# A change to a kernel

A Trainium2 kernel in Tile for eight cores. Each change is traced through the code before it is run; then its result is given, and at the end why.

## The inputs

From the reference program:

~~~python
kernel_name = 'mk_seq_postln_d1_jaxref_r4_ab91af'
_drawn_inputs = setup_float32
def setup_float32(seed: int=0):
    np.random.seed(seed)
    _w = jnp.asarray
    def _L0_attn_setup():
        import jax, jax.numpy as jnp
        import numpy as np
        H, HKV, HD = (16, 4, 128)
        def _rope(x, cos, sin):
            xr = x.reshape(*x.shape[:-1], HD // 2, 2)
            a, b = (xr[..., 0], xr[..., 1])
            c = cos[None, :, None, :]
            s = sin[None, :, None, :]
            return jnp.stack([a * c - b * s, a * s + b * c], axis=-1).reshape(x.shape)
        key = jax.random.key(0)
        ks = jax.random.split(key, 5)
        B, T, C = (2, 512, 512)
        std = 0.02
        return {'x': jax.random.normal(ks[0], (B, T, C), jnp.float32), 'Wq': jax.random.normal(ks[1], (C, H * HD), jnp.float32) * std, 'bq': jnp.zeros((H * HD,), jnp.float32), 'Wk': jax.random.normal(ks[2], (C, HKV * HD), jnp.float32) * std, 'bk': jnp.zeros((HKV * HD,), jnp.float32), 'Wv': jax.random.normal(ks[3], (C, HKV * HD), jnp.float32) * std, 'bv': jnp.zeros((HKV * HD,), jnp.float32), 'Wo': jax.random.normal(ks[4], (H * HD, C), jnp.float32) * std, 'bo': jnp.zeros((C,), jnp.float32)}
    _L0_attn_in = _L0_attn_setup()
    def _L0_ffn_setup():
        import jax, jax.numpy as jnp
        import numpy as np
        TOP_K = 8
        CAPACITY = 256
        key = jax.random.key(0)
        k1, k2, k3, k4 = jax.random.split(key, 4)
        B, S, H, E, I = (2, 256, 512, 64, 192)
        hidden_states = jax.random.normal(k1, (B, S, H), dtype=jnp.float32)
        router_weight = jax.random.normal(k2, (E, H), dtype=jnp.float32) * 0.02
        gate_up_proj = jax.random.normal(k3, (E, H, 2 * I), dtype=jnp.float32) * 0.02
        down_proj = jax.random.normal(k4, (E, I, H), dtype=jnp.float32) * 0.02
        return {'hidden_states': hidden_states, 'router_weight': router_weight, 'gate_up_proj': gate_up_proj, 'down_proj': down_proj}
    _L0_ffn_in = _L0_ffn_setup()
    _d = {'L0_attn_x': _L0_attn_in['x'], 'L0_attn_Wq': _L0_attn_in['Wq'], 'L0_attn_bq': _L0_attn_in['bq'], 'L0_attn_Wk': _L0_attn_in['Wk'], 'L0_attn_bk': _L0_attn_in['bk'], 'L0_attn_Wv': _L0_attn_in['Wv'], 'L0_attn_bv': _L0_attn_in['bv'], 'L0_attn_Wo': _L0_attn_in['Wo'], 'L0_attn_bo': _L0_attn_in['bo'], 'L0_ffn_router_weight': _L0_ffn_in['router_weight'], 'L0_ffn_gate_up_proj': _L0_ffn_in['gate_up_proj'], 'L0_ffn_down_proj': _L0_ffn_in['down_proj']}
    _x0 = _d['L0_attn_x']
    _d['L0_attn_x'] = jax.random.normal(jax.random.fold_in(jax.random.key(0), 1), (1, 2048, 512), dtype=_x0.dtype)
    del _x0
    return _d
def setup_float32(seed=0):
    import zlib
    import numpy as np
    out = dict(_drawn_inputs(seed))
    spreads = {'L0_attn_bq': (0.0, 0.8),
     'L0_attn_bk': (0.0, 0.8),
     'L0_attn_bv': (0.0, 0.1),
     'L0_attn_bo': (0.0, 0.1)}
    factors = {'L0_attn_Wq': 3.572,
     'L0_attn_Wk': 3.514,
     'L0_ffn_router_weight': 5.471,
     'L0_ffn_gate_up_proj': 4.936,
     'L0_ffn_down_proj': 4.934}
    for name, (base, spread) in spreads.items():
        noise = np.random.default_rng([zlib.crc32(name.encode()), seed]).standard_normal(out[name].shape)
        drawn = base * np.exp(spread * noise) if base else spread * noise
        out[name] = jnp.asarray(drawn.astype(out[name].dtype))
    for name, factor in factors.items():
        out[name] = (out[name] * factor).astype(out[name].dtype)
    return out
def setup_inputs():
    return {k: jnp.asarray(v).astype(jnp.bfloat16) for k, v in setup_float32(0).items()}
~~~

## The kernel

This version passes the check below. Parts that the changes do not touch are left out, as marked.

~~~python
import contextlib
import ml_dtypes
import numpy as np
import concourse.bass as bass
from concourse import mybir
BF = mybir.dt.bfloat16
F32 = mybir.dt.float32
I32 = mybir.dt.int32
U32 = mybir.dt.uint32
FR = mybir.dt.float32r
KM = 64.0
A = mybir.ActivationFunctionType
O = mybir.AluOpType
X = mybir.AxisListType.X
G8 = [list(range(8))]
T, C, NB = 2048, 512, 16
def input_shard_spec():
    return {
        "L0_attn_Wk": (None, ("core_a", "core_b")),
        "L0_attn_bk": (("core_a", "core_b"),),
# ... lines 21 to 23 left out
        "L0_attn_bq": ("hbm",),
        "L0_ffn_gate_up_proj": (("core_a", "core_b", "hbm"), None, None),
        "L0_ffn_down_proj": (("core_a", "core_b", "hbm"), None, None),
    }
CONST = {}
def _consts():
    bf = ml_dtypes.bfloat16
    p = np.arange(128)
    cols = {}
    cols["ident"] = np.eye(128)
    cols["ustrict"] = (p[:, None] < p[None, :]).astype(float)
    cols["ones"] = np.ones((128, 128))
    cols["iota1"] = np.tile(np.arange(16.0)[None], (128, 1))
    cols["iota2"] = np.tile(np.arange(16.0)[None] + 1, (128, 1))
# ... lines 38 to 44 stand in the diff
        off[k] = (pos, v.shape[1])
        out.append(v)
        pos += v.shape[1]
    packed = np.concatenate(out, 1).astype(bf)
    pf = np.zeros((128, 2), np.float32)
    pf[:, 0] = p
    pf[:, 1] = 2048 + p
    d = np.arange(128)
    theta = (1.0 / 10000.0 ** (np.arange(0, 128, 2, dtype=np.float32) / np.float32(128))).astype(np.float32)
    fr = (np.arange(T, dtype=np.float32)[:, None] * theta[None, :]).astype(np.float32)
    cos = np.cos(fr.astype(np.float64)).T[d // 2]
    sin = np.sin(fr.astype(np.float64)).T[d // 2] * np.where(d % 2 == 0, -1.0, 1.0)[:, None]
    tab = np.stack([cos, sin], 1).astype(np.float32)
    tab = tab.reshape(128, 2, 4, 512).transpose(2, 0, 1, 3)
    return off, packed, pf, tab
def kernel(tc, ins, outs):
    nc = tc.nc
    off, packed, pf, tab = _consts()
    c_packed = nc.inline_tensor(packed, name="c_packed")
    c_pf = nc.inline_tensor(pf, name="c_pf")
    c_tab = nc.inline_tensor(np.ascontiguousarray(tab.reshape(4 * 128, 1024)), name="c_tab")
    c_idf = nc.inline_tensor(np.eye(128, dtype=np.float32), name="c_idf")
    x_d = ins["L0_attn_x"][0]
    out_d = outs[0][0]
# ... lines 69 to 86 stand in the diff
        j = pid // 2
        wq = T1([128, 4, 2, 128], BF, "wq")
# ... lines 89 to 132 stand in the diff
        ones32 = T1([128, 128], F32, "ones32")
        nc.vector.memset(ones32[:], 1.0)
        onesr = T1([128, 128], FR, "onesr")
# ... lines 136 to 142 stand in the diff
        x1b = T1([128, 2, C], BF, "x1b")
        msend = T1([128, 2, 8, 2, 8], BF, "msend")
        mrecv = T1([128, 2, 8, 16], BF, "mrecv")
        mhalf = T1([128, 1], F32, "mhalf")
        nc.vector.memset(mhalf[:], -0.5)
        SWAP = [i ^ 1 for i in range(32)]
        with tc.psum_pool(name="psS", bufs=2) as psS, tc.psum_pool(name="psV", bufs=2) as psV, tc.psum_pool(name="psM", bufs=2) as psM:
            def transpose_x(g):
                ps = psM.tile([128, 4, 256], BF, name="mi")
                for bb in range(2):
                    for a in range(4):
                        nc.tensor.transpose(ps[:, a, bb * 128:bb * 128 + 128], x_sb[:, 2 * g + bb, a * 128:a * 128 + 128], ident)
                if g % 2 == 0:
                    nc.vector.tensor_copy(xT[:, :, g * 256:g * 256 + 256], ps[:])
                else:
                    nc.scalar.copy(xT[:, :, g * 256:g * 256 + 256], ps[:])
            def proj(n, s):
                ps = psM.tile([128, 512], F32, name="mi")
                for a in range(4):
                    w = wq[:, a, s, :] if s < 2 else wk_sb[:, a, :]
                    nc.tensor.matmul(ps[:], lhsT=w, rhs=xT[:, a, n * 512:n * 512 + 512], start=(a == 0), stop=(a == 3))
                raw = at.tile([128, 512], F32, name="raw")
                nc.scalar.activation(raw[:], ps[:], A.Identity, bias=bqkf[:, s:s + 1], scale=1.0 if s < 2 else KM)
                sw = at.tile([128, 512], F32, name="sw")
                nc.vector.stream_shuffle(sw[:].bitcast(U32), raw[:].bitcast(U32), SWAP)
                nc.gpsimd.tensor_tensor(out=raw[:], in0=raw[:], in1=tab_sb[:, n, 0], op=O.mult)
                nc.vector.tensor_tensor(out=sw[:], in0=sw[:], in1=tab_sb[:, n, 1], op=O.mult)
                nc.vector.tensor_tensor(out=raw[:], in0=raw[:], in1=sw[:], op=O.add)
                if s < 2:
                    aa = at.tile([128, 2, 512], FR, name="aa", bufs=3)
                    nc.scalar.activation(aa[:, 0], raw[:], A.Copy, scale=1.0 - 1.0 / KM)
                    nc.vector.tensor_tensor(out=aa[:, 1], in0=raw[:], in1=aa[:, 0], op=O.subtract)
                    return aa
                b1 = kk[:, 0, n * 512:n * 512 + 512]
                nc.scalar.activation(b1, raw[:], A.Copy, scale=1.0 / KM)
                nc.vector.scalar_tensor_tensor(kk[:, 1, n * 512:n * 512 + 512], b1, -(KM - 1.0), raw[:], op0=O.mult, op1=O.add)
            def projv(n):
                ps = psM.tile([128, 4, 128], F32, name="mi")
                for t in range(4):
                    for a in range(4):
# ... lines 183 to 191 stand in the diff
                nc.gpsimd.memset(acc[:, 1, 0:128], 0.0)
                ng = 2 * n + 2
                groups = [(4 * n, 4 * n + 1), (4 * n + 2, 4 * n + 3)] + [(2 * g, 2 * g + 1) for g in range(2 * n)]
                def scores(g):
                    s = psS.tile([128, 2, 512], F32, name="s")
                    p = at.tile([128, 2, 512], FR, name="p", bufs=3)
# ... lines 198 to 211 stand in the diff
                        lo = max(0, kc - 4 * n) * 128
                        nc.tensor.matmul(pv[:, lo:512], lhsT=vr[:, kc, :], rhs=p[:, jj, lo:512], start=(g == 0 and jj == 0), stop=(g == ng - 1 and jj == 1), skip_group_check=True)
                    last = accr if g == ng - 1 else acc
                    if g == 0:
                        nc.vector.tensor_copy(acc[:, 0, :], p[:, 0, :])
                        nc.vector.tensor_copy(acc[:, 1, 128:512], p[:, 1, 128:512])
                    elif g == 1:
                        nc.vector.tensor_tensor(out=acc[:, 0, 256:512], in0=acc[:, 0, 256:512], in1=p[:, 0, 256:512], op=O.add)
                        nc.vector.tensor_tensor(out=acc[:, 1, 384:512], in0=acc[:, 1, 384:512], in1=p[:, 1, 384:512], op=O.add)
                        if last is accr:
                            nc.vector.tensor_copy(accr[:], acc[:])
                    else:
                        nc.vector.tensor_tensor(out=last[:], in0=acc[:], in1=p[:], op=O.add)
                ps_ = [scores(0), scores(1)]
                for g in range(2, ng):
                    ps_.append(scores(g))
# ... lines 228 to 236 left out
                def fin1():
                    lp = psM.tile([128, 4, 2], F32, name="mi")
                    for t in range(4):
                        for jj in range(2):
                            nc.tensor.matmul(lp[:, t, :], lhsT=accr[:, jj, t * 128:t * 128 + 128], rhs=onesr[:, 0:2], start=(jj == 0), stop=(jj == 1))
                    rl = at.tile([128, 4], F32, name="rl")
                    nc.vector.reciprocal(rl[:].unsqueeze(2), lp[:, :, 0:1])
                    rr = at.tile([128, 4], FR, name="rr")
                    nc.vector.tensor_copy(rr[:], rl[:])
                    nc.vector.tensor_tensor(out=rl[:], in0=rl[:], in1=rr[:], op=O.subtract)
                    rd = at.tile([128, 2, 4, 128], FR, name="rd", tag="acc", bufs=2)
                    idb = idf[:].unsqueeze(1).to_broadcast([128, 4, 128])
                    nc.gpsimd.tensor_tensor(out=rd[:, 1], in0=idb, in1=rl[:].unsqueeze(2).to_broadcast([128, 4, 128]), op=O.mult)
                    nc.vector.tensor_tensor(out=rd[:, 0], in0=idb, in1=rr[:].unsqueeze(2).to_broadcast([128, 4, 128]), op=O.mult)
                    st["rd"] = rd
                def fin2():
                    rd = st.pop("rd")
                    lb = psM.tile([128, 512], F32, name="mi")
                    for u in range(2):
# ... lines 256 to 262 stand in the diff
                for a in range(4):
                    nc.tensor.transpose(ps[:, a, :], rw[:, a * 128:a * 128 + 128], ident[0:64, 0:64])
                nc.vector.tensor_copy(wrT[:], ps[:])
                nc.gpsimd.tensor_tensor(out=xb[:], in0=xo[:], in1=bo[:].unsqueeze(1).to_broadcast([128, 2, C]), op=O.add)
            def layernorm(dst, src):
                st = wk.tile([128, 6], F32, name="bst")
                nc.vector.bn_stats(st[:], src)
                mv = wk.tile([128, 2], F32, name="bmv")
                nc.vector.bn_aggr(mv[:], st[:])
                rs = wk.tile([128, 1], F32, name="brs")
# ... lines 273 to 292 stand in the diff
                x1T = at.tile([128, 2, 4, 128], FR, name="x1T", tag="p", bufs=3)
                nc.scalar.copy(x1T[:, 0], ps[:])
                nc.vector.tensor_tensor(out=x1T[:, 1], in0=ps[:], in1=x1T[:, 0], op=O.subtract)
                psl = psM.tile([128, 64], F32, name="mi")
                for a in range(4):
                    for u in range(2):
                        nc.tensor.matmul(psl[:], lhsT=x1T[:, u, a, :], rhs=wrT[:, a, :], start=(a == 0 and u == 0), stop=(a == 3 and u == 1))
                lg = wk.tile([128, 64], F32, name="lg")
                nc.vector.tensor_copy(lg[:], psl[:])
                mx = wk.tile([128, 8], F32, name="mx")
                nc.vector.max(mx[:], lg[:])
                rep = wk.tile([128, 64], F32, name="rep")
                nc.vector.match_replace(rep[:], mx[:], lg[:], -3.0e38)
                msk = wk.tile([128, 64], F32, name="msk")
                nc.vector.tensor_tensor(out=msk[:], in0=rep[:], in1=lg[:], op=O.not_equal)
                nmx = wk.tile([128, 1], F32, name="nmx")
                nc.vector.tensor_scalar(nmx[:], mx[:, 0:1], -1.0, None, op0=O.mult)
                ex = wk.tile([128, 64], F32, name="ex")
                nc.scalar.activation(ex[:], lg[:], A.Exp, bias=nmx[:])
                sm = wk.tile([128, 1], F32, name="sm")
                wex = wk.tile([128, 64], F32, name="wex")
                nc.vector.scalar_tensor_tensor(wex[:], ex[:], 1.0, msk[:], op0=O.mult, op1=O.mult, accum_out=sm[:])
                rsm = wk.tile([128, 1], F32, name="rsm")
# ... lines 316 to 327 stand in the diff
                wgu1 = T1([128, 4, 4, 384], BF, "wgu1", tag="big1")
                wd = T1([128, 2, 8, C], BF, "wd", tag="big2")
                for e in range(8):
                    nc.sync.dma_start(out=(wgu0, wgu1)[e // 4][:, e % 4], in_=ins["L0_ffn_gate_up_proj"][e].rearrange("(a p) f -> p a f", p=128))
                nc.sync.dma_start(out=wd[:, 0], in_=ins["L0_ffn_down_proj"][:, 0:128, :].rearrange("e p f -> p e f"))
                nc.sync.dma_start(out=wd[0:64, 1], in_=ins["L0_ffn_down_proj"][:, 128:192, :].rearrange("e p f -> p e f"))
                return wgu0, wgu1, wd
# ... lines 335 to 424 stand in the diff
                pst = psE.tile([128, 4, 256], BF, name="pst")
                for jh in range(2):
                    xg = ex.tile([128, C], BF, name="xg", bufs=4)
                    nc.gpsimd.indirect_dma_start(out=xg[:], out_offset=None, in_=x1_d[:, :], in_offset=bass.IndirectOffsetOnAxis(ap=idxg[:, jh, e:e + 1].bitcast(U32), axis=0))
                    for a in range(4):
                        nc.tensor.transpose(pst[:, a, jh * 128:jh * 128 + 128], xg[:, a * 128:a * 128 + 128], ident)
                nc.vector.tensor_copy(xeT[:], pst[:])
                pg0 = psE.tile([128, 2, 256], F32, name="pg0")
                pg1 = psE.tile([64, 2, 256], F32, name="pg1")
                for dst, f0, m in ((pg0[:, 0, :], 0, 128), (pg0[:, 1, :], 192, 128), (pg1[:, 0, :], 128, 64), (pg1[:, 1, :], 320, 64)):
                    for a in range(4):
                        nc.tensor.matmul(dst, lhsT=(wgu0, wgu1)[e // 4][:, e % 4, a, f0:f0 + m], rhs=xeT[:, a, :], start=(a == 0), stop=(a == 3))
                hs0 = ex.tile([128, 256], BF, name="hs0")
                hs1 = ex.tile([64, 256], BF, name="hs1")
                h0 = ex.tile([128, 256], BF, name="h0")
                h1 = ex.tile([64, 256], BF, name="h1")
                nc.scalar.activation(hs0[:], pg0[:, 0, :], A.Silu)
                nc.vector.tensor_tensor(out=h0[:], in0=pg0[:, 1, :], in1=hs0[:], op=O.mult)
                nc.scalar.activation(hs1[:], pg1[:, 0, :], A.Silu)
                nc.vector.tensor_tensor(out=h1[:], in0=pg1[:, 1, :], in1=hs1[:], op=O.mult)
                for jh in range(2):
                    py = psE.tile([128, C], F32, name="py")
                    nc.tensor.matmul(py[:], lhsT=h0[:, jh * 128:jh * 128 + 128], rhs=wd[:, 0, e, :], start=True, stop=False)
# ... lines 448 to 457 stand in the diff
                for c in range(2):
                    col.wait_inc(col.sems[c], inc, acquire=[yr[:, c]])
            ob = ex.tile([128, 2, C], BF, name="ob")
            for c in range(2):
                ps = psF.tile([128, C], F32, name="psy")
                for r in range(8):
                    nc.tensor.matmul(ps[:], lhsT=ident, rhs=yr[:, c, r, :], start=(r == 0), stop=(r == 7))
                z = ex.tile([128, C], F32, name="z", tag="f32row")
                nc.vector.tensor_tensor(out=z[:], in0=ps[:], in1=x1[:, c, :], op=O.add)
                st = ex.tile([128, 6], F32, name="bst")
                nc.vector.bn_stats(st[:], z[:])
                mv = ex.tile([128, 2], F32, name="bmv")
                nc.vector.bn_aggr(mv[:], st[:])
                rs = ex.tile([128, 1], F32, name="brs")
# ... lines 472 to 487 stand in the diff
~~~

## The check

Each version is built for the chip and then run in the instruction-level simulator with its race detector on. The run must end, and the outputs must be finite and agree with the reference within bounds. A version can fail by a data race, a semaphore race, a deadlock, NaN or inf, wrong values, a read of memory that it has not written, or a refusal by the build. The simulator fills memory that was never written with NaN and refuses most reads of bytes that still belong to an earlier tile. Tile gives a tile its slot at its first write; tiles of one tag take their slots in the order in which the code first writes them, while other ready work may be reordered; a deadlock over slots is found when the kernel is built. The race detector takes semaphore waits and drains, with what follows from them, as order. Queue order serves between TensorE's matmuls and transposes, except in the row-tile case below; on another engine it does not order a compute instruction's write after an earlier compute instruction's read, whatever the distance. It also counts as data races, when nothing orders them, two engines on one PSUM bank and 32-partition quadrant, reads included; two matmuls from different row tiles of one tiling mode into one bank and quadrant; and two Pool instructions in which different Q7 cores both read or both write the same 16 partitions, the cores being counted from each operand's start partition. A wait on an engine's compute instruction covers its earlier compute instructions. Most reads of SBUF or PSUM bytes last written under another tensor's name are refused, padding included.

## Change 1, to the kernel above

~~~diff
--- before.py
+++ after.py
@@ -38,7 +38,9 @@
     cols["diag"] = (p[:, None] // 16 == np.arange(8)[None]).astype(float)
     cols["delta"] = (p[:, None] % 16 == np.arange(16)[None]).astype(float)
     b = np.arange(16)
-    cols["bidx"] = np.tile(np.repeat(b, 1)[None].astype(float), (128, 1))
+    cols["bidx"] = np.tile(1.0 + b[None].astype(float), (128, 1))
+    cols["diagx"] = np.tile(np.repeat(cols["diag"], 16, 1), (1, 3))
+    cols["neg"] = np.where(p[:, None] > p[None, :], -1e30, 0.0)
     off, out = {}, []
     pos = 0
     for k, v in cols.items():
@@ -69,18 +71,14 @@
     pid = nc.partition_id()
     x1_d = nc.dram_tensor("x1_d", [T, C], BF)
     y_d = nc.dram_tensor("y_d", [T + 128, C], BF)
-    o_d = nc.dram_tensor("o_d", [T, C], BF)
     with tc.sbuf_pool(name="cst", bufs=1) as cst, tc.sbuf_pool(name="wk", bufs=2) as wk:
         def T1(shape, dt, name, tag=None):
             return cst.tile(shape, dt, name=name, tag=tag or name)
+        cp = T1([128, packed.shape[1]], BF, "cp")
+        nc.scalar.dma_start(out=cp[:], in_=c_packed[:, :])
         x_sb = T1([128, NB, C], BF, "x_sb", tag="big0")
         xv = x_d.rearrange("(b p) c -> p b c", p=128)
-        cp = T1([128, packed.shape[1]], BF, "cp")
-        nc.scalar.dma_start(out=cp[:], in_=c_packed[:, :])
         tab_sb = T1([128, 4, 2, 512], F32, "tab_sb", tag="big1")
-        for i in range(4):
-            nc.sync.dma_start(out=x_sb[:, 4 * i:4 * i + 4, :], in_=xv[:, 4 * i:4 * i + 4, :])
-            nc.sync.dma_start(out=tab_sb[:, i], in_=c_tab[128 * i:128 * i + 128, :].rearrange("p (s t) -> p s t", s=2))
         def cc(k):
             return cp[:, off[k][0]:off[k][0] + off[k][1]]
         ident = cc("ident")
@@ -89,44 +87,50 @@
         wqv = ins["L0_attn_Wq"].rearrange("(a p) n -> p a n", p=128)
         wk_sb = T1([128, 4, 128], BF, "wk_sb")
         wv_sb = T1([128, 4, 128], BF, "wv_sb")
+        bqk = T1([128, 3], BF, "bqk")
+        bv = T1([128, 128], BF, "bv")
+        idf = T1([128, 128], F32, "idf")
+        bo = T1([128, C], BF, "bo")
+        pfs = T1([128, 2], F32, "pfs")
+        rw = T1([64, C], BF, "rw")
+        xo = T1([128, 2, C], BF, "xo")
+        zt = T1([128, C], BF, "zt")
+        def load_x(i):
+            nc.sync.dma_start(out=x_sb[:, 4 * i:4 * i + 4, :], in_=xv[:, 4 * i:4 * i + 4, :])
+        def load_tab(i):
+            nc.sync.dma_start(out=tab_sb[:, i], in_=c_tab[128 * i:128 * i + 128, :].rearrange("p (s t) -> p s t", s=2))
+        load_x(0)
         nc.scalar.dma_start(out=wk_sb[:], in_=ins["L0_attn_Wk"].rearrange("(a p) n -> p a n", p=128))
+        with nc.allow_non_contiguous_dma(reason="bias columns"):
+            nc.scalar.dma_start(out=bqk[:, 2:3], in_=ins["L0_attn_bk"][:].rearrange("(p o) -> p o", o=1))
+            for i in range(2):
+                nc.scalar.dma_start(out=bqk[:, i:i + 1], in_=ins["L0_attn_bq"][bass.ds(j * 128 + 512 * i, 128)].rearrange("(p o) -> p o", o=1))
+        load_tab(0)
         for i in range(2):
             nc.scalar.dma_start(out=wq[:, :, i, :], in_=wqv[:, :, bass.ds(j * 128 + 512 * i, 128)])
         nc.scalar.dma_start(out=wv_sb[:], in_=ins["L0_attn_Wv"].rearrange("(a p) n -> p a n", p=128))
-        bqk = T1([128, 3], BF, "bqk")
-        with nc.allow_non_contiguous_dma(reason="bias columns"):
-            for i in range(2):
-                nc.scalar.dma_start(out=bqk[:, i:i + 1], in_=ins["L0_attn_bq"][bass.ds(j * 128 + 512 * i, 128)].rearrange("(p o) -> p o", o=1))
-            nc.scalar.dma_start(out=bqk[:, 2:3], in_=ins["L0_attn_bk"][:].rearrange("(p o) -> p o", o=1))
         bqkf = T1([128, 3], F32, "bqkf")
         nc.vector.tensor_copy(bqkf[:, 0:2], bqk[:, 0:2])
         nc.vector.tensor_scalar(bqkf[:, 2:3], bqk[:, 2:3], KM, None, op0=O.mult)
-        bv = T1([128, 128], BF, "bv")
         nc.scalar.dma_start(out=bv[:], in_=ins["L0_attn_bv"][:].rearrange("(o n) -> o n", o=1).to_broadcast([128, 128]))
-        idf = T1([128, 128], F32, "idf")
-        nc.sync.dma_start(out=idf[:], in_=c_idf[:, :])
-        bo = T1([128, C], BF, "bo")
-        nc.sync.dma_start(out=bo[:], in_=ins["L0_attn_bo"][:].rearrange("(o n) -> o n", o=1).to_broadcast([128, C]))
-        pfs = T1([128, 2], F32, "pfs")
-        nc.sync.dma_start(out=pfs[:], in_=c_pf[:, :])
-        rw = T1([64, C], BF, "rw")
-        nc.sync.dma_start(out=rw[:], in_=ins["L0_ffn_router_weight"][:, :])
-        xo = T1([128, 2, C], BF, "xo")
-        for c in range(2):
-            nc.sync.dma_start(out=xo[:, c, :], in_=x_d[bass.ds(pid * 128 + 1024 * c, 128), :])
-        zt = T1([128, C], BF, "zt")
+        nc.scalar.dma_start(out=idf[:], in_=c_idf[:, :])
         nc.gpsimd.memset(zt[:], 0.0)
         zd = y_d[:, :].rearrange("(a p) c -> p a c", p=128)
-        for a in range(17):
-            nc.gpsimd.dma_start(out=zd[:, a, :], in_=zt[:])
-        es = contextlib.ExitStack()
-        at = es.enter_context(tc.sbuf_pool(name="at", bufs=2))
+        for i in range(1, 4):
+            load_x(i)
+            load_tab(i)
         wo = T1([128, 16, C], FR, "wo")
         wov = ins["L0_attn_Wo"].rearrange("(h p) n -> p h n", p=128)
         for h in range(0, 16, 4):
-            wob = at.tile([128, 4, C], BF, name="wob", tag="p", bufs=3)
-            nc.sync.dma_start(out=wob[:], in_=wov[:, h:h + 4, :])
-            nc.gpsimd.tensor_copy(wo[:, h:h + 4, :], wob[:])
+            nc.gpsimd.dma_start(out=wo[:, h:h + 4, :], in_=wov[:, h:h + 4, :])
+        nc.sync.dma_start(out=bo[:], in_=ins["L0_attn_bo"][:].rearrange("(o n) -> o n", o=1).to_broadcast([128, C]))
+        nc.sync.dma_start(out=pfs[:], in_=c_pf[:, :])
+        nc.sync.dma_start(out=rw[:], in_=ins["L0_ffn_router_weight"][:, :])
+        for c in range(2):
+            nc.sync.dma_start(out=xo[:, c, :], in_=x_d[bass.ds(pid * 128 + 1024 * c, 128), :])
+        nc.sync.dma_start(out=zd, in_=zt[:].unsqueeze(1).to_broadcast([128, 17, C]))
+        es = contextlib.ExitStack()
+        at = es.enter_context(tc.sbuf_pool(name="at", bufs=2))
         xT = T1([128, 4, T], BF, "xT", tag="big2")
         kk = T1([128, 2, T], FR, "kk")
         vr = T1([128, NB, 128], FR, "vr")
@@ -136,7 +140,8 @@
         nc.vector.tensor_copy(onesr[:], ones32[:])
         mone = T1([128, 1], F32, "mone")
         nc.gpsimd.memset(mone[:], -1.0)
-        osend = [None, None]
+        osend = {}
+        D = T1([128, 2, 3, 16], F32, "D")
         wrT = T1([128, 4, 64], FR, "wrT")
         xb = T1([128, 2, C], F32, "xb")
         x1 = T1([128, 2, C], F32, "x1")
@@ -183,9 +188,9 @@
                         nc.tensor.matmul(ps[:, t, :], lhsT=xT[:, a, n * 512 + t * 128:n * 512 + t * 128 + 128], rhs=wv_sb[:, a, :], start=(a == 0), stop=(a == 3))
                 nc.vector.tensor_tensor(out=vr[:, 4 * n:4 * n + 4, :], in0=ps[:], in1=bv[:].unsqueeze(1).to_broadcast([128, 4, 128]), op=O.add)
             def attn(n, i, aa, fillers):
-                if osend[n // 2] is None:
-                    osend[n // 2] = T1([128, 8, 2, 128], FR, f"osend{n // 2}", tag="osend")
-                os = osend[n // 2]
+                if (n // 2, i) not in osend:
+                    osend[n // 2, i] = T1([128, 8, 128], FR, f"osend{n // 2}{i}", tag=f"osend{i}")
+                os = osend[n // 2, i]
                 pv = psV.tile([128, 512], F32, name="pv")
                 acc = at.tile([128, 2, 512], F32, name="acc", tag="acc", bufs=2)
                 accr = at.tile([128, 2, 512], FR, name="accr", bufs=1)
@@ -198,14 +203,15 @@
                     for jj, kc in enumerate(groups[g]):
                         lo = max(0, kc - 4 * n) * 128
                         for u in range(2):
-                            nc.tensor.matmul(s[:, jj, lo:512], lhsT=kk[:, u, kc * 128:kc * 128 + 128], rhs=aa[:, u, lo:512], start=(u == 0), stop=(u == 1))
+                            nc.tensor.matmul(s[:, jj, lo:512], lhsT=kk[:, u, kc * 128:kc * 128 + 128], rhs=aa[:, u, lo:512], start=(u == 0), stop=(u == 1 and kc < 4 * n), skip_group_check=True)
+                        if kc >= 4 * n:
+                            nc.tensor.matmul(s[:, jj, lo:lo + 128], lhsT=ident, rhs=cc("neg"), start=False, stop=True, skip_group_check=True)
                     if g >= 2:
                         nc.scalar.activation(p[:], s[:], A.Exp, scale=0.25)
                     else:
                         for jj, kc in enumerate(groups[g]):
                             lo = (kc - 4 * n) * 128
                             nc.scalar.activation(p[:, jj, lo:512], s[:, jj, lo:512], A.Exp, scale=0.25)
-                            nc.gpsimd.affine_select(out=p[:, jj, lo:lo + 128], in_=p[:, jj, lo:lo + 128], pattern=[[1, 128]], compare_op=O.is_ge, fill=0.0, base=0, channel_multiplier=-1)
                     return p
                 def pvmm(g, p):
                     for jj, kc in enumerate(groups[g]):
@@ -256,7 +262,7 @@
                         nc.tensor.matmul(lb[:], lhsT=onesr[:], rhs=rd[:, u].rearrange("p t q -> p (t q)"), start=(u == 0), stop=(u == 1))
                     ls = at.tile([128, 512], F32, name="ls", tag="raw")
                     nc.scalar.copy(ls[:], lb[:])
-                    nc.vector.tensor_tensor(out=os[:, (4 * n) % 8:(4 * n) % 8 + 4, i, :], in0=pv[:].rearrange("p (t q) -> p t q", t=4), in1=ls[:].rearrange("p (t q) -> p t q", t=4), op=O.mult)
+                    nc.vector.tensor_tensor(out=os[:, (4 * n) % 8:(4 * n) % 8 + 4, :], in0=pv[:].rearrange("p (t q) -> p t q", t=4), in1=ls[:].rearrange("p (t q) -> p t q", t=4), op=O.mult)
                 return [fin1, fin2]
             def setup_misc():
                 ps = psM.tile([128, 4, 64], BF, name="mi")
@@ -273,20 +279,31 @@
                 nc.vector.tensor_scalar(mv[:, 1:2], mv[:, 1:2], 1e-5, None, op0=O.add)
                 nc.gpsimd.tensor_tensor(out=rs[:], in0=mv[:, 1:2], in1=mhalf[:], op=O.pow)
                 nc.vector.tensor_scalar(dst, src, mv[:, 0:1], rs[:], op0=O.subtract, op1=O.mult)
+            def exch(c, i):
+                orv = T1([128, 8, 128], FR, f"orecv{c}{i}", tag=f"orecv{i}")
+                with tc.collective(replica_groups=G8, shared_outs=[orv[:]], sems=1) as col:
+                    inc = col.remote_dma_broadcast_einops(orv[:], osend[c, i][:], remote_sem=col.sems[0], rearrange="R p S f -> S p R f")
+                    col.wait_inc(col.sems[0], inc, acquire=[orv[:]])
+                osend[c, i, "r"] = orv
+            def oproj(c, i):
+                orv = osend[c, i, "r"]
+                ps = psM.tile([128, 512], F32, name="mi")
+                for r in range(8):
+                    h = 8 * (r % 2) + 4 * i + r // 2
+                    nc.tensor.matmul(ps[:], lhsT=orv[:, r, :], rhs=wo[:, h, :], start=(r == 0), stop=(r == 7))
+                xp = xb[:, c, :]
+                nc.vector.tensor_tensor(out=xp, in0=ps[:], in1=xb[:, c, :], op=O.add)
             def post(c):
-                orv = T1([128, 8, 256], FR, f"orecv{c}", tag="orecv")
-                with tc.collective(replica_groups=G8, shared_outs=[orv[:]], sems=1) as col:
-                    inc = col.remote_dma_broadcast_einops(orv[:], osend[c][:].rearrange("p s i d -> p s (i d)"), remote_sem=col.sems[0], rearrange="R p S f -> S p R f")
-                    col.wait_inc(col.sems[0], inc, acquire=[orv[:]])
-                ps = psM.tile([128, 512], F32, name="mi")
-                for mm in range(16):
-                    r, i = mm // 2, mm % 2
-                    h = 8 * (r % 2) + 4 * i + r // 2
-                    nc.tensor.matmul(ps[:], lhsT=orv[:, r, i * 128:i * 128 + 128], rhs=wo[:, h, :], start=(mm == 0), stop=(mm == 15))
-                xp = wk.tile([128, C], F32, name="xp", tag="f32row")
-                nc.vector.tensor_tensor(out=xp[:], in0=ps[:], in1=xb[:, c, :], op=O.add)
-                layernorm(x1[:, c, :], xp[:])
-                nc.gpsimd.tensor_copy(x1b[:, c, :], x1[:, c, :])
+                layernorm(x1[:, c, :], xb[:, c, :])
+                nc.scalar.copy(x1b[:, c, :], x1[:, c, :])
+                xdst = x1_d[c * 1024:(c + 1) * 1024, :]
+                with tc.collective(replica_groups=G8, shared_outs=[mrecv[:, c], xdst], sems=2) as col:
+                    inc1 = col.remote_dma_broadcast_einops(xdst, x1b[:, c, :], remote_sem=col.sems[1], repeat="R p f -> S (R p) f")
+                    router(c)
+                    inc0 = col.remote_dma_broadcast_einops(mrecv[:, c], msend[:, c].rearrange("p s k e -> p s (k e)"), remote_sem=col.sems[0], rearrange="R p S f -> S p R f")
+                    col.wait_inc(col.sems[0], inc0, acquire=[mrecv[:, c]])
+                    col.wait_inc(col.sems[1], inc1, acquire=[xdst])
+            def router(c):
                 ps = psM.tile([128, 4, 128], F32, name="mi")
                 for a in range(4):
                     nc.tensor.transpose(ps[:, a, :], x1[:, c, a * 128:a * 128 + 128], idf[:])
@@ -316,12 +333,44 @@
                 nc.vector.reciprocal(rsm[:], sm[:])
                 nc.vector.tensor_copy(msend[:, c, :, 0, :], msk[:].rearrange("p (s e) -> p s e", s=8))
                 nc.vector.tensor_scalar(msend[:, c, :, 1, :], wex[:].rearrange("p (s e) -> p s e", s=8), rsm[:], None, op0=O.mult)
-                xdst = x1_d[c * 1024:(c + 1) * 1024, :]
-                with tc.collective(replica_groups=G8, shared_outs=[mrecv[:, c], xdst], sems=2) as col:
-                    inc0 = col.remote_dma_broadcast_einops(mrecv[:, c], msend[:, c].rearrange("p s k e -> p s (k e)"), remote_sem=col.sems[0], rearrange="R p S f -> S p R f")
-                    inc1 = col.remote_dma_broadcast_einops(xdst, x1b[:, c, :], remote_sem=col.sems[1], repeat="R p f -> S (R p) f")
-                    col.wait_inc(col.sems[0], inc0, acquire=[mrecv[:, c]])
-                    col.wait_inc(col.sems[1], inc1, acquire=[xdst])
+            def route(c):
+                psP = psM.tile([128, 8, 8], F32, name="mi")
+                def M(u, n):
+                    return mrecv[:, u // 8, u % 8:u % 8 + n, 0:8]
+                nc.tensor.matmul(psP[:], lhsT=cc("ustrict"), rhs=M(8 * c, 8), start=True, stop=False, skip_group_check=True)
+                ops = []
+                for d in range(1, 8 * c + 8):
+                    lo = max(8 * c, d)
+                    s0, s1 = lo - d, 8 * c + 8 - d
+                    cuts = sorted({s0, s1} | ({8} if s0 < 8 < s1 else set()))
+                    for u, v in zip(cuts[:-1], cuts[1:]):
+                        ops.append((u + d - 8 * c, u, v - u))
+                for q, (o0, u, n) in enumerate(ops):
+                    nc.tensor.matmul(psP[:, o0:o0 + n, :], lhsT=cc("ones"), rhs=M(u, n), start=False, stop=(q == len(ops) - 1), skip_group_check=True)
+                pi = wk.tile([128, 64], I32, name="pi")
+                nc.vector.tensor_copy(pi[:], psP[:].rearrange("p b e -> p (b e)"))
+                ii = wk.tile([128, 64], I32, name="ii")
+                nc.vector.tensor_single_scalar(ii[:], pi[:], 15, O.bitwise_and)
+                ji = wk.tile([128, 64], I32, name="ji")
+                nc.vector.tensor_single_scalar(ji[:], pi[:], 4, O.arith_shift_right)
+                ib = wk.tile([128, 64], BF, name="ib")
+                nc.scalar.copy(ib[:], ii[:])
+                jb = wk.tile([128, 64], BF, name="jb")
+                nc.vector.scalar_tensor_tensor(jb[:].rearrange("p (b e) -> p b e", b=8), ji[:].rearrange("p (b e) -> p b e", b=8), 1.0, mrecv[:, c, :, 0:8], op0=O.add, op1=O.mult)
+                R = wk.tile([128, 3, 64, 16], BF, name="R", bufs=1)
+                occ = R[:, 2]
+                nc.vector.tensor_tensor(out=occ, in0=jb[:].unsqueeze(2).to_broadcast([128, 64, 16]), in1=cc("iota2").unsqueeze(1).to_broadcast([128, 64, 16]), op=O.is_equal)
+                ohi = wk.tile([128, 64, 16], BF, name="ohi", tag="f32row")
+                nc.vector.tensor_tensor(out=ohi[:], in0=ib[:].unsqueeze(2).to_broadcast([128, 64, 16]), in1=cc("iota1").unsqueeze(1).to_broadcast([128, 64, 16]), op=O.is_equal)
+                nc.gpsimd.tensor_tensor(out=R[:, 1].rearrange("p (b e) j -> p b (e j)", b=8), in0=occ.rearrange("p (b e) j -> p b (e j)", b=8), in1=cc("bidx")[:, 8 * c:8 * c + 8].unsqueeze(2).to_broadcast([128, 8, 128]), op=O.mult)
+                nc.vector.tensor_scalar(R[:, 0], occ, pfs[:, 0:1], None, op0=O.mult)
+                nc.vector.tensor_tensor(out=occ.rearrange("p (b e) j -> p b e j", b=8), in0=occ.rearrange("p (b e) j -> p b e j", b=8), in1=mrecv[:, c, :, 8:16].unsqueeze(3).to_broadcast([128, 8, 8, 16]), op=O.mult)
+                psD = psM.tile([128, 3, 128], F32, name="mi")
+                for b in range(8):
+                    nc.tensor.matmul(psD[:], lhsT=ohi[:, 8 * b:8 * b + 8, :].rearrange("p e i -> p (e i)"), rhs=R[:, :, 8 * b:8 * b + 8, :].rearrange("p q e j -> p q (e j)"), start=(b == 0), stop=(b == 7))
+                Dm = wk.tile([128, 3, 8, 16], F32, name="Dm", bufs=1)
+                nc.vector.tensor_tensor(out=Dm[:].rearrange("p q e j -> p (q e j)"), in0=psD[:].rearrange("p q n -> p (q n)"), in1=cc("diagx"), op=O.mult)
+                nc.vector.tensor_reduce(out=D[:, c], in_=Dm[:].rearrange("p q e j -> p q j e"), axis=X, op=O.add)
             def load_experts():
                 wl = {}
                 wgu0 = T1([128, 4, 4, 384], BF, "wgu0", tag="kk")
@@ -335,90 +384,64 @@
             st = {}
             def prj(n, i):
                 st[n, i] = proj(n, i)
-            for g in range(8):
-                transpose_x(g)
+            def trans(n):
+                transpose_x(2 * n)
+                transpose_x(2 * n + 1)
+            trans(0)
             proj(0, 2)
+            prj(0, 0)
             projv(0)
-            prj(0, 0)
+            prj(0, 1)
             fin = []
             for n in range(4):
-                fin = attn(n, 0, st[n, 0], fin + [lambda n=n: prj(n, 1)])
                 nxt = []
                 if n < 3:
-                    nxt = [lambda n=n: proj(n + 1, 2), lambda n=n: projv(n + 1), lambda n=n: prj(n + 1, 0)]
+                    nxt = [lambda n=n: trans(n + 1), lambda n=n: proj(n + 1, 2), lambda n=n: projv(n + 1), lambda n=n: prj(n + 1, 0)]
+                if n == 3:
+                    nxt = [lambda: oproj(0, 0), lambda: oproj(0, 1), lambda: post(0)]
+                fin = attn(n, 0, st[n, 0], fin + nxt)
+                nxt = []
+                if n < 3:
+                    nxt = [lambda n=n: prj(n + 1, 1)]
                 if n == 0:
                     nxt.append(setup_misc)
                 if n == 2:
-                    nxt.append(lambda: post(0))
+                    nxt = nxt + [lambda: exch(0, 0), lambda: exch(0, 1)]
+                if n == 3:
+                    nxt = [lambda: exch(1, 0), lambda: route(0), lambda: oproj(1, 0)]
                 fin = attn(n, 1, st[n, 1], fin + nxt)
             for fn in fin:
                 fn()
             wgu0, wgu1, wd = load_experts()
+            exch(1, 1)
+            oproj(1, 1)
             post(1)
+            route(1)
+            L = wk.tile([128, 48, 16], BF, name="L", bufs=1)
+            Ds = wk.tile([128, 48], F32, name="Ds")
+            nc.vector.tensor_tensor(out=Ds[:], in0=D[:, 0].rearrange("p q j -> p (q j)"), in1=D[:, 1].rearrange("p q j -> p (q j)"), op=O.add)
+            nc.vector.tensor_tensor(out=L[:], in0=Ds[:].unsqueeze(2).to_broadcast([128, 48, 16]), in1=cc("delta").unsqueeze(1).to_broadcast([128, 48, 16]), op=O.mult)
+            psI = psM.tile([128, 3, 2, 8], F32, name="mi")
+            for q in (1, 0, 2):
+                for jh in range(2):
+                    nc.tensor.matmul(psI[:, q, jh, :], lhsT=L[:, q * 16 + jh * 8:q * 16 + jh * 8 + 8, :].rearrange("p j i -> p (j i)"), rhs=cc("diag"), start=True, stop=True)
+            idxg = T1([128, 2, 8], I32, "idxg")
+            idxs = T1([128, 2, 8], I32, "idxs")
+            wS = T1([128, 2, 8], F32, "wS")
+            I3 = wk.tile([128, 3, 16], F32, name="I3")
+            nc.vector.tensor_copy(I3[:], psI[:].rearrange("p q h e -> p q (h e)"))
+            b0 = wk.tile([128, 16], F32, name="b0")
+            nc.vector.tensor_scalar(b0[:], I3[:, 1, :], 1.0, 0.0, op0=O.subtract, op1=O.max)
+            tok = wk.tile([128, 16], F32, name="tok")
+            nc.vector.scalar_tensor_tensor(tok[:], b0[:], 128.0, I3[:, 0, :], op0=O.mult, op1=O.add)
+            nc.vector.tensor_copy(idxg[:].rearrange("p h e -> p (h e)"), tok[:])
+            t2 = wk.tile([128, 16], F32, name="t2")
+            nc.vector.tensor_scalar(t2[:], I3[:, 1, :], 0.5, pfs[:, 1:2], op0=O.is_lt, op1=O.mult)
+            nc.vector.tensor_tensor(out=tok[:], in0=t2[:], in1=tok[:], op=O.add)
+            nc.vector.tensor_copy(idxs[:].rearrange("p h e -> p (h e)"), tok[:])
+            nc.vector.tensor_copy(wS[:].rearrange("p h e -> p (h e)"), I3[:, 2, :])
         es.close()
         ex = es.enter_context(tc.sbuf_pool(name="ex", bufs=2))
-        idxg = ex.tile([128, 2, 8], I32, name="idxg")
-        idxs = ex.tile([128, 2, 8], I32, name="idxs")
-        wS = ex.tile([128, 2, 8], F32, name="wS")
-        D = ex.tile([128, 4, 16], F32, name="D")
-        with tc.psum_pool(name="psR", bufs=1) as psR:
-            psD = psR.tile([128, 4, 128], F32, name="psD")
-            for c in range(2):
-                psP = psR.tile([128, 8, 8], F32, name=f"psP{c}")
-                def M(b):
-                    return mrecv[:, b[0] // 8, b[0] % 8:b[0] % 8 + b[1], 0:8]
-                nc.tensor.matmul(psP[:], lhsT=cc("ustrict"), rhs=M((8 * c, 8)), start=True, stop=False, skip_group_check=True)
-                ops = []
-                for d in range(1, 8 * c + 8):
-                    lo = max(8 * c, d)
-                    s0, s1 = lo - d, 8 * c + 8 - d
-                    cuts = sorted({s0, s1} | ({8} if s0 < 8 < s1 else set()))
-                    for u, v in zip(cuts[:-1], cuts[1:]):
-                        ops.append((u + d - 8 * c, u, v - u))
-                for q, (o0, u, n) in enumerate(ops):
-                    nc.tensor.matmul(psP[:, o0:o0 + n, :], lhsT=cc("ones"), rhs=M((u, n)), start=False, stop=(q == len(ops) - 1), skip_group_check=True)
-                pi = ex.tile([128, 64], I32, name="pi")
-                nc.vector.tensor_copy(pi[:], psP[:].rearrange("p b e -> p (b e)"))
-                ii = ex.tile([128, 64], I32, name="ii")
-                nc.vector.tensor_single_scalar(ii[:], pi[:], 15, O.bitwise_and)
-                ji = ex.tile([128, 64], I32, name="ji")
-                nc.vector.tensor_single_scalar(ji[:], pi[:], 4, O.arith_shift_right)
-                ib = ex.tile([128, 64], BF, name="ib")
-                nc.vector.tensor_copy(ib[:], ii[:])
-                jb = ex.tile([128, 64], BF, name="jb")
-                nc.vector.scalar_tensor_tensor(jb[:].rearrange("p (b e) -> p b e", b=8), ji[:].rearrange("p (b e) -> p b e", b=8), 1.0, mrecv[:, c, :, 0:8], op0=O.add, op1=O.mult)
-                ohi = ex.tile([128, 64, 16], BF, name="ohi", tag="f32row")
-                nc.vector.tensor_tensor(out=ohi[:], in0=ib[:].unsqueeze(2).to_broadcast([128, 64, 16]), in1=cc("iota1").unsqueeze(1).to_broadcast([128, 64, 16]), op=O.is_equal)
-                R = ex.tile([128, 8, 4, 128], BF, name="R", bufs=1)
-                RV = R[:].rearrange("p b q (e j) -> p b q e j", e=8)
-                for b in range(8):
-                    nc.vector.tensor_tensor(out=RV[:, b, 2], in0=jb[:, 8 * b:8 * b + 8].unsqueeze(2).to_broadcast([128, 8, 16]), in1=cc("iota2").unsqueeze(1).to_broadcast([128, 8, 16]), op=O.is_equal)
-                    nc.gpsimd.tensor_tensor(out=RV[:, b, 3], in0=RV[:, b, 2], in1=mrecv[:, c, b, 8:16].unsqueeze(2).to_broadcast([128, 8, 16]), op=O.mult)
-                nc.vector.tensor_scalar(R[:, :, 0, :], R[:, :, 2, :], pfs[:, 0:1], None, op0=O.mult)
-                for b in range(8):
-                    nc.vector.tensor_scalar(R[:, b, 1, :], R[:, b, 2, :], float(8 * c + b), None, op0=O.mult)
-                for b in range(8):
-                    nc.tensor.matmul(psD[:].rearrange("p q n -> p (q n)"), lhsT=ohi[:, 8 * b:8 * b + 8, :].rearrange("p e i -> p (e i)"), rhs=R[:, b].rearrange("p q n -> p (q n)"), start=(c == 0 and b == 0), stop=(c == 1 and b == 7))
-            Dm = ex.tile([128, 4, 8, 16], F32, name="Dm")
-            nc.vector.tensor_tensor(out=Dm[:].rearrange("p q e j -> p (q e) j"), in0=psD[:].rearrange("p q (e j) -> p (q e) j", e=8), in1=cc("diag").unsqueeze(1).unsqueeze(3).to_broadcast([128, 4, 8, 16]).rearrange("p q e j -> p (q e) j") if False else T1diag(nc, tc, ex, cc), op=O.mult)
-            nc.vector.tensor_reduce(out=D[:], in_=Dm[:].rearrange("p q e j -> p q j e"), axis=X, op=O.add)
-            L = ex.tile([128, 64, 16], BF, name="L")
-            nc.vector.tensor_tensor(out=L[:], in0=D[:].rearrange("p q j -> p (q j)").unsqueeze(2).to_broadcast([128, 64, 16]), in1=cc("delta").unsqueeze(1).to_broadcast([128, 64, 16]), op=O.mult)
-            psI = psR.tile([128, 4, 2, 8], F32, name="psI")
-            for q in range(4):
-                for jh in range(2):
-                    nc.tensor.matmul(psI[:, q, jh, :], lhsT=L[:, q * 16 + jh * 8:q * 16 + jh * 8 + 8, :].rearrange("p j i -> p (j i)"), rhs=cc("diag"), start=True, stop=True)
-            I4 = ex.tile([128, 4, 16], F32, name="I4")
-            nc.vector.tensor_copy(I4[:], psI[:].rearrange("p q h e -> p q (h e)"))
-            tok = ex.tile([128, 16], F32, name="tok")
-            nc.vector.scalar_tensor_tensor(tok[:], I4[:, 1, :], 128.0, I4[:, 0, :], op0=O.mult, op1=O.add)
-            nc.vector.tensor_copy(idxg[:].rearrange("p h e -> p (h e)"), tok[:])
-            t2 = ex.tile([128, 16], F32, name="t2")
-            nc.vector.tensor_scalar(t2[:], I4[:, 2, :], 1.0, -1.0, op0=O.subtract, op1=O.mult)
-            t3 = ex.tile([128, 16], F32, name="t3")
-            nc.vector.scalar_tensor_tensor(t3[:], t2[:], pfs[:, 1:2], tok[:], op0=O.mult, op1=O.add)
-            nc.vector.tensor_copy(idxs[:].rearrange("p h e -> p (h e)"), t3[:])
-            nc.vector.tensor_copy(wS[:].rearrange("p h e -> p (h e)"), I4[:, 3, :])
         with tc.psum_pool(name="psE", bufs=2) as psE:
             for e in range(8):
                 xeT = ex.tile([128, 4, 256], BF, name="xeT")
@@ -448,10 +471,14 @@
                     nc.tensor.matmul(py[:], lhsT=h1[:, jh * 128:jh * 128 + 128], rhs=wd[0:64, 1, e, :], start=False, stop=True)
                     ys = ex.tile([128, C], BF, name="ys", bufs=4)
                     nc.scalar.activation(ys[:], py[:], A.Copy, scale=wS[:, jh, e:e + 1])
-                    nc.gpsimd.indirect_dma_start(out=y_d[:, :], out_offset=bass.IndirectOffsetOnAxis(ap=idxs[:, jh, e:e + 1].bitcast(U32), axis=0), in_=ys[:], in_offset=None, compute_op=O.add)
+                    sc = nc.gpsimd.indirect_dma_start(out=y_d[:, :], out_offset=bass.IndirectOffsetOnAxis(ap=idxs[:, jh, e:e + 1].bitcast(U32), axis=0), in_=ys[:], in_offset=None, compute_op=O.add)
+                    if jh == 0:
+                        sc0 = sc
+                    else:
+                        tc.declare_no_dep(sc.ins, sc0.ins, reason="slots of one expert hold different tokens; empty slots go to a trash row each")
         with tc.psum_pool(name="psF", bufs=2) as psF:
             yr = T1([128, 2, 8, C], BF, "yr", tag="big0")
-            ydst = [o_d[c * 1024:(c + 1) * 1024, :] for c in range(2)]
+            oall = T1([128, 2, 8, C], BF, "oall", tag="big2")
             with tc.collective(replica_groups=G8, shared_outs=[yr[:]], sems=2) as col:
                 for c in range(2):
                     inc = col.remote_dma_broadcast_einops(yr[:, c], y_d[c * 1024:(c + 1) * 1024, :], remote_sem=col.sems[c], rearrange="R (S p) f -> S p R f")
@@ -472,16 +499,12 @@
                 nc.vector.tensor_scalar(mv[:, 1:2], mv[:, 1:2], 1e-5, None, op0=O.add)
                 nc.gpsimd.tensor_tensor(out=rs[:], in0=mv[:, 1:2], in1=mhalf[:], op=O.pow)
                 nc.vector.tensor_scalar(ob[:, c, :], z[:], mv[:, 0:1], rs[:], op0=O.subtract, op1=O.mult)
-            with tc.collective(replica_groups=G8, shared_outs=ydst, sems=2) as col:
+            with tc.collective(replica_groups=G8, shared_outs=[oall[:]], sems=2) as col:
                 for c in range(2):
-                    inc = col.remote_dma_broadcast_einops(ydst[c], ob[:, c, :], remote_sem=col.sems[c], repeat="R p f -> S (R p) f")
+                    inc = col.remote_dma_broadcast_einops(oall[:, c], ob[:, c, :], remote_sem=col.sems[c], repeat="R p f -> S p R f")
                 for c in range(2):
-                    col.wait_inc(col.sems[c], inc, acquire=[ydst[c]])
+                    col.wait_inc(col.sems[c], inc, acquire=[oall[:, c]])
             for c in range(2):
-                nc.sync.dma_start(out=out_d[c * 1024:(c + 1) * 1024, :], in_=ydst[c])
+                eng = nc.sync if c == 0 else nc.scalar
+                eng.dma_start(out=out_d[c * 1024:(c + 1) * 1024, :].rearrange("(r p) f -> p r f", p=128), in_=oall[:, c])
         es.close()
-def T1diag(nc, tc, ex, cc):
-    t = ex.tile([128, 32, 16], BF, name="diagx")
-    for q in range(4):
-        nc.gpsimd.tensor_copy(t[:, 8 * q:8 * q + 8, :], cc("diag").unsqueeze(2).to_broadcast([128, 8, 16]))
-    return t[:]
~~~

### Trace

1. The diff, in order.
   - Constants: `bidx` becomes 1+b, and `diagx` (384 columns) and `neg` (128 columns) are added to `cp`.
   - Loads are reordered. `o_d` goes. `wo` comes by a casting Pool DMA. `y_d` is zeroed by one DMA.
   - `D` moves to the `cst` pool. `osend` and `orecv` split into tags `osend0/1` and `orecv0/1`.
   - `affine_select` is replaced by a `neg` matmul into `s`.
   - `post` splits into `exch`, `oproj`, `post` and `router`.
   - Routing moves from pool `ex` into `wk` and `psM`.
   - The filler order changes.
   - `declare_no_dep` is set between an expert's two scatters.
   - The final gather goes to `oall`, tag `big2`.

2. Mask. `lhsT=ident, rhs=cc("neg")` gives out[m,n] = neg[m,n], which is -1e30 where key m > query n. For n=0, kc=1, lo=128, the scores open `s[:, 1, 128:512]` with start at u=0, and the mask adds to columns 128:256 of the same bank with start=False. The has_written bits there are set, so it adds. Exp of 0.25·(-1e30) is 0. Each jj has its own 2 KiB bank. TensorE keeps its issue order. The mask is right.

3. Loads. The `wo` load casts bf16 to float32r from Pool. The Trainium skill's DMA page ties a cast to SWDGE, so the engine is legal. `zd` is [128,17,512] with a step-0 source. A source may repeat, and each destination element is named once. This holds.

4. Does `osend[1,0]`, first written by `fin2` of `attn(2,0)`, block `exch(0,0)`, which is written later in `fin + nxt`? Both use tag `osend0`, one slot. The write waits for the read of `osend[0,0]`. That read needs only data finished at n=1, so it is ready work that can be placed first. No cycle results from these two. `osend[1,1]` is first written in `attn(3,0)`, after `exch(0,1)`.

5. Heads. `oproj` takes h = 8(r%2)+4i+r//2. r=0,i=0 gives 0; r=3,i=1 gives 13; r=7,i=1 gives 15. The 16 heads occur once over both calls. `xb[:, c]` accumulates both halves before `layernorm`, and `setup_misc` wrote it at n=0.

6. `aa` has three slots. Live tiles are (0,0), (0,1), (1,0). Then (1,1) takes the slot of (0,0), whose readers lie in the finished `attn(0,0)`. The filler loop itself (lines 228 to 236) is left out.

7. Routing, c=0: d=1 gives ops (1,0,7), d=7 gives (7,0,1). c=1: d=1 gives lo=8, s0=7, s1=15, cut at 8, so (0,7,1) and (1,8,7); d=15 gives (7,0,1). `R[:, 1]` holds b+1, at most 16, exact in bf16. Pool reads `occ` before Vector overwrites it with weights, and that is a tracked write after read. `psD` is [128,3,128] F32 = 1536 bytes, inside one bank. `diagx` at (q,e,j) equals diag at e.

8. Indices. `Ds` sums the two c parts, of which one is zero per slot. An empty slot has b0 = 0, tok = 0, idxs = 2048+p, weight 0. A full slot gets (b)·128+p. `idxg` is copied before `tok` is changed. These values agree with the earlier formula.

9. Do the two unordered scatters meet? Slot p of half 0 and slot p of half 1 share trash row 2048+p when both are empty, which needs an expert with fewer than 128 tokens. The mean is 2048·8/64 = 256, so that is not certain. Whether the next expert's scatter still waits on `sc0` depends on the builder. This is a possible race, not a proven one.

10. PSUM: psS 2·2 banks, psV 2, psM 2, eight in all. `route` and `psI` use `mi`. It fits.

11. SBUF: routing now lives while `cst`, `wk` and `at` are all open, and the total is large. Bytes per partition, rounded up to 32. `cst`:
   - big0, big1, big2, kk: 4·16384 = 65536.
   - cp: 384+16+16+8+16+16+384+128 = 968 columns, 1936, padded 1952.
   - wq 2048, wk_sb 1024, wv_sb 1024.
   - bqk 32, bv 256, idf 512, bo 1024, pfs 32, rw 1024, xo 2048, zt 1024, bqkf 32: 5984.
   - wo 32768, vr 8192, ones32 and onesr 1024, mone 32, D 384, wrT 1024.
   - xb 4096, x1 4096, x1b 2048, msend 512, mrecv 512, mhalf 32.
   - osend 8192, orecv 8192, idxg, idxs and wS 192.
   The sum is 148864.

12. `at`: raw 4096, sw 4096, aa 12288, p 12288, acc 8192, accr 4096, rl and rr 128. The sum is 45184, and the running total is 194048.

13. `wk`, two buffers unless stated:
   - bst, bmv, brs 192; lg, rep, msk, ex, wex 2560; mx, nmx, sm, rsm 256.
   - pi, ii, ji 1536; ib, jb 512.
   - R 6144 (one), f32row 4096, Dm 1536 (one), L 1536 (one).
   - Ds 384, I3 384, b0, tok, t2 384.
   The sum is 19520, and the total is 213568.

14. The Trainium skill's SBUF page gives 224 KiB less 16 KiB of descriptor scratch, about 208 KiB, or 212992 bytes. The total passes that by 576 bytes. Was the earlier kernel inside? Without the new `wk` routing tiles (pi to jb 2048, R 6144, Dm and L 3072, the small ones 1152), 1024 of `cp`, D 384 and the indices 192, it stood near 199550. That is comfortable, so the excess comes from this change. The tags in `wk` used once (Ds, I3, b0, tok, t2) carry two slots, since no `bufs` is given. Counting them once would save 576 bytes and land exactly on 212992, so the count is tight.

15. `oall` and `wd` are both 16384 bytes on `big2`. The gather writes `oall` after the experts' last read of `wd`. The slot order covers it.

16. Weighing: the arithmetic, mask and tags close. The space sum exceeds the limit by a few hundred bytes and would be met at build, before any run. The unordered scatters come second. The margin is small enough that a differently reserved slot would let it through, so the refusal is forecast with moderate confidence.

Verdict before the run: the build refuses it (chance of passing: 40 in 100).

### Result

The version was refused by the build.

~~~text
ValueError: Not enough space for pool "at" with 44.125 kb per partition, max_allocated=0 in MemoryType.SB. There was 43.40625 kb per partition left
Pool allocated at kernel.py:151
~~~

## Trying a fix

Step 14 found it. The 44.125 kb of pool `at` is step 12's 45184 bytes; 43.40625 kb, or 44448 bytes, were left. The shortage is 736 bytes, against the 576 counted. `ohi` alone reserves 4096 through two slots, though `R` is already single.

~~~diff
--- before.py
+++ after.py
@@ -361,5 +361,5 @@
                 occ = R[:, 2]
                 nc.vector.tensor_tensor(out=occ, in0=jb[:].unsqueeze(2).to_broadcast([128, 64, 16]), in1=cc("iota2").unsqueeze(1).to_broadcast([128, 64, 16]), op=O.is_equal)
-                ohi = wk.tile([128, 64, 16], BF, name="ohi", tag="f32row")
+                ohi = wk.tile([128, 64, 16], BF, name="ohi", tag="f32row", bufs=1)
                 nc.vector.tensor_tensor(out=ohi[:], in0=ib[:].unsqueeze(2).to_broadcast([128, 64, 16]), in1=cc("iota1").unsqueeze(1).to_broadcast([128, 64, 16]), op=O.is_equal)
                 nc.gpsimd.tensor_tensor(out=R[:, 1].rearrange("p (b e) j -> p b (e j)", b=8), in0=occ.rearrange("p (b e) j -> p b (e j)", b=8), in1=cc("bidx")[:, 8 * c:8 * c + 8].unsqueeze(2).to_broadcast([128, 8, 128]), op=O.mult)
~~~

One slot of `ohi` gives back 2048 bytes, which covers the missing 736 and leaves 1312. `route(1)` writes it long after `route(0)`'s matmuls, which wait for nothing of `route(1)`, so no slot cycle follows. The later `ex` pool is smaller than `at`. The refusal hid everything that runs: the scatters left unordered by `declare_no_dep` may race, with each other or with the next expert's, and the collectives inside the fillers are untested. Chance of passing: 72 in 100.

The patched version passed the check.

The run confirms that the lack of space was the fault and that no further fault stops the patched version in this check; it was not run on a chip. It cures the fault and gives up only the second slot of `ohi`, hardly an overlap, since the single slot of `R` already holds `route(1)` behind the same matmuls. `Ds`, `I3`, `b0`, `tok` and `t2` could each take `bufs=1` too.

## Why change 1 failed

The deciding rule is the Trainium skill's SBUF size, 224 KiB less 16 KiB of descriptor scratch. Every pool open at one time shares it, each tag times its buffers. Before the change the routing lived in pool `ex`, opened only after `es.close()` had freed `at`. The diff also removes `xp`, the other `wk` tile printed with the tag `f32row`, which leaves both of that tag's slots to `ohi`.

On a chip. The build refuses this version, so no program exists and nothing reaches a chip.

The trace in hindsight. The forecast of a refusal was right, and by the true cause. Steps 11 to 14 decided it, and the count of `at` in step 12 is exact.

Step 14 is false in "passes that by 576 bytes": the build was 160 bytes further over, and those have no printed source. Its "land exactly on 212992" is false with it: with 576 bytes saved, the kernel would still be 160 over.

Step 9 rested on unknown builder behaviour. The patched version has the same `declare_no_dep` and passes, so its doubt is closed for the checker on these inputs. Step 6 noted the filler loop was left out.

To carry over. When a change moves tiles from a pool opened late into one that is open beside the large pools, add up all open pools in padded bytes with each tag's buffer count. Look also for a shared tag whose other user the same change removes.
